# A change to a kernel

A Trainium2 kernel in raw Bass. Each change is traced through the code before it is run; then its result is given, and at the end why.

## The inputs

From the reference program:

~~~python
kernel_name = 'mk_vit_tower_cls_d1_tok_img2048_r4_5ffa75'
~~~

The reference program's inputs, by name, type and shape:

~~~text
x: float32 [8, 256, 64, 2]
cls_tok: float32 [1, 1, 512]
L0_tok_log_dt: float32 [256]
L0_tok_B_ri: float32 [256, 64, 2]
L0_tok_inv_A_real: float32 [256, 64]
L0_tok_A_imag: float32 [256, 64]
L0_attn_c_attn_w: float32 [576, 512]
L0_attn_c_attn_b: float32 [576]
L0_attn_c_proj_w: float32 [512, 512]
L0_attn_c_proj_b: float32 [512]
L0_ffn_router_w: float32 [32, 512]
L0_ffn_expert_bias: float32 [32]
L0_ffn_gate_w: float32 [32, 256, 512]
L0_ffn_up_w: float32 [32, 256, 512]
L0_ffn_down_w: float32 [32, 512, 256]
L0_ffn_shared_gate_w: float32 [256, 512]
L0_ffn_shared_up_w: float32 [256, 512]
L0_ffn_shared_down_w: float32 [512, 256]
~~~

## The kernel

This version passes the check below. Parts that the changes do not touch are left out, as marked.

~~~python
from contextlib import ExitStack
import numpy as np
import concourse.bass as bass
from concourse import mybir
NCH = 8
SEQ = 512
DM = 512
HD = 32
EPS = 1e-5
NEXP = 32
FF = 256
ALPHA = 7.0
NT = 17
# ... lines 14 to 19 left out
def exponential(V, done, out, x, t, k, scale):
# ... lines 21 to 23 left out
    LN2_LO = float(np.log(2.0)) - LN2_HI
    done(V.tensor_scalar(t, x, -88.0, 89.0, ALU.max, ALU.min))
    done(V.tensor_scalar(k, t, float(1 / np.log(2.0)), ROUND, ALU.mult, ALU.add))
    done(V.tensor_scalar(k, k, ROUND, None, ALU.subtract))
    done(V.scalar_tensor_tensor(out=t, in0=k, scalar=-LN2_HI, in1=t, op0=ALU.mult, op1=ALU.add))
    done(V.scalar_tensor_tensor(out=t, in0=k, scalar=-LN2_LO, in1=t, op0=ALU.mult, op1=ALU.add))
    done(V.tensor_scalar(scale, k, 127.0, None, ALU.add))
    done(V.tensor_scalar(scale, scale, 23, None, ALU.logical_shift_left))
# ... lines 32 to 36 left out
        done(V.scalar_tensor_tensor(out=k, in0=k, scalar=1 / fact[n], in1=t, op0=ALU.add, op1=ALU.mult))
    done(V.scalar_tensor_tensor(out=out, in0=k, scalar=1.0, in1=scale.bitcast(mybir.dt.float32), op0=ALU.add, op1=ALU.mult))
def ssm_stage(nc, T, H, at, preload):
    f32 = mybir.dt.float32
# ... lines 41 to 52 left out
    with ExitStack() as ctx:
        sb = lambda name, shape, dt=f32: ctx.enter_context(nc.sbuf_tensor(name, shape, dt))
        sem = lambda name: ctx.enter_context(nc.semaphore(name))
# ... lines 56 to 117 left out
        def _(act):
# ... lines 119 to 125 left out
            nc.scalar.copy(at["wh"][:], at["watt"][:]).then_inc(high_ready, 1)
            nc.scalar.copy(at["oh"][:], at["wo"][:]).then_inc(high_ready, 1)
# ... lines 128 to 138 left out
            bias = at["battn"]
            for b in range(2):
                for j in range(4):
                    rows = slice(32 * j, 32 * j + 32)
                    nc.scalar.activation(at["kz"][rows, b, j, 0:1], cqk[rows, 0:1], ACT.Identity, bias=bias[rows, 4:5])
            for b in range(2):
                nc.scalar.activation(at["kT"][:, b, 0:1], cqk[:, 0:1], ACT.Identity, bias=bias[:, 4:5])
            nc.scalar.activation(cv, cqk[:, 128:256], ACT.Identity, bias=bias[:, 5:6]).then_inc(cls_act, 1)
# ... lines 147 to 155 left out
        def _(dve):
# ... lines 157 to 163 left out
            V.memset(at["r2"][:], 0.0)
            V.memset(at["kT"][:, :, 1 + 2 * 128:], 0.0)
            V.memset(at["kz"][:], 0.0)
            V.memset(at["power"][:], -0.5).then_inc(zeroed, 1)
# ... lines 168 to 230 left out
            for ch in range(CHUNKS):
                n, i0 = ch % 2, ch * IC
                v, q = vb[n], qb[n]
                dve.wait_ge(low_copied, 2 * ch + 2)
                if ch == 0:
                    dve.wait_ge(zq_ready, 2)
                for k in range(3):
                    m, a = LOW << k, 1 << k
                    for r in range(2):
                        zz = zq[:, k, r, ch].unsqueeze(2).unsqueeze(3).to_broadcast([128, 2 * IC, NCH, a])
                        V.tensor_tensor(tq[:, r, :, :, 0:a],
                                        q[:].rearrange("q r i c a -> q (r i) c a")[:, :, :, 0:a], zz, ALU.mult)
                    for r in range(2):
                        zz = z[:, 3 + k, r, i0:i0 + IC].unsqueeze(1).unsqueeze(3).to_broadcast([128, 2, IC, m])
                        last = V.tensor_tensor(tv[:, r, :, :, 0:m], v[:, :, :, 0:m], zz, ALU.mult)
                    done(last)
                    re, im = slice(0, IC), slice(IC, 2 * IC)
                    V.tensor_tensor(q[:, 0, :, :, a:2 * a], tq[:, 0, re, :, 0:a], tq[:, 1, im, :, 0:a], ALU.add)
                    V.tensor_tensor(q[:, 1, :, :, a:2 * a], tq[:, 0, im, :, 0:a], tq[:, 1, re, :, 0:a], ALU.subtract)
# ... lines 250 to 257 stand in the diff
            selv = at["selv"]
            dve.wait_ge(cls_pe, 4)
            V.tensor_tensor(selv[32:48], selv[32:48], ctp[32:48, 0:128].unsqueeze(1).to_broadcast([16, 4, 128]), ALU.mult)
            V.tensor_tensor(cls, cls, at["bo"][:], ALU.add).then_inc(cls_added, 1)
            dve.wait_ge(cls_added, 1)
            V.tensor_tensor(cls, cls, cqk[:], ALU.add).then_inc(cls_added, 1)
            dve.wait_ge(cls_added, 2)
        @block.tensor
        def _(pe):
            ident, watt, wo = at["ident"], at["watt"], at["wo"]
            pe.wait_ge(cls_xn, 1)
            for kc in range(KC):
                last = nc.tensor.transpose(ctp[:, kc * 128:(kc + 1) * 128], cx[:, kc * 128:(kc + 1) * 128], ident[:])
            last.then_inc(cls_pe, 1)
            pe.wait_ge(cls_act, 1)
            for m in (4, 5):
                for kc in range(KC):
                    last = nc.tensor.matmul(cqk[:, (m - 4) * 128:(m - 3) * 128], watt[:, kc, m * 128:(m + 1) * 128],
                                            cT[:, kc, 0:128], start=(kc == 0), stop=(kc == KC - 1))
            last.then_inc(cls_pe, 1)
            pe.wait_ge(cls_act, 2)
            nc.tensor.transpose(ctp[:, 0:128], cv, ident[:]).then_inc(cls_pe, 1)
# ... lines 280 to 283 left out
                n = ch % 2
                pe.wait_ge(powers_ready, ch + 1)
                if ch >= 2:
                    pe.wait_ge(prod_taken, ch - 1)
                for i in range(IC):
                    for p in range(2):
                        h = slice(64 * p, 64 * p + 64)
                        for r in range(2):
                            last = nc.tensor.matmul(ps[n][h, i, :], qb[n][h, r, i].rearrange("q c a -> q (c a)"), vb[n][h, r, i, :],
                                                    start=(r == 0), stop=(r == 1))
                last.then_inc(prod_ready, 1)
        @block.gpsimd
        def _(pool):
            pool.wait_ge(preloaded, 16 * len(preload))
            nc.gpsimd.tensor_scalar(at["battn"][:, 0:4], at["battn"][:, 0:4], float(HD) ** -0.5, None, ALU.mult).then_inc(bias_scaled, 1)
            pool.wait_ge(zeroed, 1)
            pool.wait_ge(cls_var, 1)
            nc.gpsimd.tensor_tensor(cst[:, 9:10], cst[:, 8:9], at["power"][:], ALU.pow).then_inc(cls_rstd, 1)
            pool.wait_ge(bias_scaled, 1)
# ... lines 303 to 318 stand in the diff
    }
    tiles.update({n: ctx.enter_context(nc.sbuf_tensor("at_" + n, s, dt)) for n, (s, dt) in made.items()})
    return tiles, loads + [(H[:, NT - 1, :], T["cls"].partition_broadcast(128))]
def attention_stage(nc, T, H, inputs):
    f32, bf16, fr = mybir.dt.float32, mybir.dt.bfloat16, mybir.dt.float32r
    ALU, ACT, AX = mybir.AluOpType, mybir.ActivationFunctionType, mybir.AxisListType
    KC = DM // 128
    NB = 4
    STEPS = 2 * NB
    ITERS = NCH // NB
    GROUPS = 4 * STEPS
    NK = 1 + 2 * 128
    CLS = 2 * NCH
    SCALE = float(HD) ** -0.5
    def tp_order():
        for n in range(STEPS):
            if n % 2 == 0:
                yield from (("x", n // 2, 0), ("x", n // 2, 1), ("v", n // 2, 0))
            for j in range(4):
                g = 4 * n + j - 1
                if g >= 0:
                    yield from (("p", g, kc) for kc in range(1 + (g // 4) % 2))
                if j == 1 and n > 0:
                    yield ("r", n - 1, 0)
        yield from (("p", GROUPS - 1, 0), ("p", GROUPS - 1, 1), ("r", STEPS - 1, 0))
    TP = {use: k for k, use in enumerate(tp_order())}
    TP_USES = len(TP) // 2
    assert len(TP) % 2 == 0
    def qk_order():
        for n in range(STEPS):
            if n % 2 == 0:
                yield from (("qkv", n // 2, m) for m in range(6))
            if n > 0:
                yield from (("rb", n - 1, 0), ("pr", n - 1, 0))
        yield from (("rb", STEPS - 1, 0), ("pr", STEPS - 1, 0))
    QK = {use: k for k, use in enumerate(qk_order())}
    QK_USES = len(QK)
    with ExitStack() as ctx:
        sb = lambda name, shape, dt=f32: ctx.enter_context(nc.sbuf_tensor("at_" + name, shape, dt))
# ... lines 358 to 364 stand in the diff
        mv = sb("mv", [128, 2, 2])
        ve = sb("ve", [128, 2])
        rstd = sb("rstd", [128, 2])
        xn = sb("xn", [128, 2, DM])
        xh, xl = sb("xh", [128, KC, 256], fr), sb("xl", [128, KC, 256], fr)
        qh, ql = sb("qh", [128, 2, 4, 128], fr), sb("ql", [128, 2, 4, 128], fr)
        kh, kl = sb("kh", [128, 2, 4, NK + 1], fr), sb("kl", [128, 2, 4, NK + 1], fr)
        kp = sb("kp", [128, 2, NK + 1], fr)
        ch, cl = sb("ch", [128, 512], fr), sb("cl", [128, 512], fr)
# ... lines 374 to 380 stand in the diff
        rb = sb("rb", [128, 512])
        ctxT = sb("ctxT", [128, 512])
        S = [pb(f"S{m}", [128, 512]) for m in range(4)]
        tp = [pb(f"tp{k}", [128, 512]) for k in range(2)]
        qk = pb("qk", [128, 512])
        cx = pb("cx", [128, 512])
        banks = (qk, cx)
        var_ready, rstd_ready = sem("var_ready"), sem("rstd_ready")
        xn_ready = sem("xn_ready")
        hb_ready = sem("hb_ready")
        tp_full = [sem(f"tp_full{k}") for k in range(2)]
        tp_free = [sem(f"tp_free{k}") for k in range(2)]
        qk_full, qk_free = sem("qk_full"), sem("qk_free")
        sc_full, max_done, exp_done = sem("sc_full"), sem("max_done"), sem("exp_done")
        pg_read, p0_done = sem("pg_read"), sem("p0_done")
        rec_ready = sem("rec_ready")
        pv_done, ctx_ready = sem("pv_done"), sem("ctx_ready")
        xh_ready = sem("xh_ready")
        high_ready, keys_ready, ch_ready, ctx_split = sem("high_ready"), sem("keys_ready"), sem("ch_ready"), sem("ctx_split")
        stats, aggr = sem("stats"), sem("aggr")
        turn, dve_turn, pool_turn = sem("turn"), sem("dve_turn"), sem("pool_turn")
# ... lines 402 to 404 left out
        with nc.Block() as block:
            @block.tensor
            def _(pe):
                with pe.Fori(0, ITERS) as it:
                    def project_in(b):
                        for p in range(2):
# ... lines 411 to 413 left out
                            for kc in range(KC):
                                last = nc.tensor.transpose(tp[bank][:, kc * 128:(kc + 1) * 128],
                                                           xn[:, p, kc * 128:(kc + 1) * 128], ident[:])
# ... lines 417 to 419 left out
                            pe.wait_ge(tp_free[bank], uses + 1)
                        pe.wait_ge(ctx_ready, it * STEPS + 2 * b + (1 if b == 0 else 0))
                        for m in range(6):
                            pe.wait_ge(qk_free, it * QK_USES + QK[("qkv", b, m)] + (1 if m == 0 else 0) + 1)
                            for kc in range(KC):
                                for w_, x_ in ((wh, xh), (wh, xl), (wl, xh)):
                                    last = nc.tensor.matmul(banks[m % 2][:, 0:256],
                                                            w_[:, kc, m * 128:(m + 1) * 128], x_[:, kc, :],
                                                            start=(kc == 0 and x_ is xh and w_ is wh),
                                                            stop=(kc == KC - 1 and w_ is wl))
                            last.then_inc(qk_full, 1)
                        bank, uses = transposed(it, ("v", b, 0))
                        pe.wait_ge(qk_free, it * QK_USES + QK[("qkv", b, 5)] + 3)
                        pe.wait_ge(tp_free[bank], uses)
                        for p in range(2):
                            last = nc.tensor.transpose(tp[bank][:, 128 * p:128 * p + 128],
                                                       vT[:, 128 * p:128 * p + 128], ident[:])
                        last.then_inc(tp_full[bank], 1)
# ... lines 438 to 460 stand in the diff
                            for m in range(4):
                                last = nc.tensor.transpose(tp[bank][:, m * 128:(m + 1) * 128],
                                                           pg[:, g % 2, m, 1 + 128 * kc:129 + 128 * kc], ident[:])
                            last.then_inc(tp_full[bank], 1)
                        pe.wait_ge(tp_full[bank], uses)
                        pe.sem_inc(pg_read, 1)
                    def context(n):
                        b, p = n // 2, n % 2
                        bank, uses = transposed(it, ("r", n, 0))
                        pe.wait_ge(rec_ready, it * STEPS + n + 1)
                        pe.wait_ge(p0_done, it * GROUPS + 4 * n + 6)
                        pe.wait_ge(tp_free[bank], uses)
                        pe.sem_inc(turn, 1)
                        nc.tensor.transpose(tp[bank][:, 0:128], r2[:, n % 2, :], ident[:]).then_inc(tp_full[bank], 1)
                        for k in range(2):
                            last = max(TP[("p", 4 * n + j, kc)] for j in range(4) for kc in range(1 + p)
                                       if TP[("p", 4 * n + j, kc)] % 2 == k)
                            pe.wait_ge(tp_free[k], it * TP_USES + last // 2 + 2)
                        pe.wait_ge(ctx_ready, it * STEPS + n + 1)
                        pe.sem_inc(turn, 1)
                        for kc in range(1 + p):
                            for j in range(4):
                                nc.tensor.matmul(cx[32 * j:32 * j + 32, :], vtok[:, b % 2, kc, :], pt[:, j, n % 2 + kc, :],
                                                 start=(kc == 0), stop=False, skip_group_check=True)
# ... lines 485 to 487 left out
                        for m in range(4):
                            last = nc.tensor.matmul(cx[:, m * 128:(m + 1) * 128], selv[:, m, :], rp[:, n % 2, :],
                                                    start=False, stop=True, skip_group_check=True)
                        last.then_inc(pv_done, 1)
                        for m in range(4):
                            last = nc.tensor.matmul(qk[:, m * 128:(m + 1) * 128], selh[:, m, :], rp[:, n % 2, :],
                                                    start=(m == 0), stop=True, skip_group_check=True)
                        last.then_inc(qk_full, 1)
                    def project_out(n):
# ... lines 497 to 499 left out
                        for m in range(4):
                            for c_, o_ in ((ch, oh), (ch, ol), (cl, oh)):
                                last = nc.tensor.matmul(qk[:], c_[:, m * 128:(m + 1) * 128], o_[:, m, :],
                                                        start=(m == 0 and c_ is ch and o_ is oh), stop=(m == 3 and c_ is cl))
                        last.then_inc(qk_full, 1)
                    for n in range(STEPS):
                        if n % 2 == 0:
                            project_in(n // 2)
                        for j in range(4):
                            scores(n, j)
                            if 4 * n + j > 0:
                                transpose_probs(4 * n + j - 1)
                            if j == 1 and n > 0:
                                context(n - 1)
                            if j == 3 and n > 0:
                                project_out(n - 1)
                    transpose_probs(GROUPS - 1)
                    context(STEPS - 1)
                    project_out(STEPS - 1)
            @block.scalar
# ... lines 520 to 526 stand in the diff
                        if bank == 0:
                            act.wait_ge(tp_full[0], uses)
                            A.copy(dst, view(tp[0])).then_inc(tp_free[0], 1)
                    def project_in(b):
                        for p in range(2):
                            bank, uses = transposed(it, ("x", b, p))
                            act.wait_ge(tp_full[bank], uses)
                            A.copy(xh[:, :, 128 * p:128 * p + 128],
                                   tp[bank][:].rearrange("p (k t) -> p k t", k=KC)).then_inc(xh_ready, 1)
                        for m in range(6):
                            act.wait_ge(qk_full, it * QK_USES + QK[("qkv", b, m)] + 1)
                            src = banks[m % 2][:, 0:256]
                            if m == 0:
                                act.wait_ge(pv_done, it * STEPS + 2 * b + 1)
                            if m == 4:
                                for j in range(4):
                                    rows = slice(32 * j, 32 * j + 32)
                                    A.activation(kz[rows, b % 2, j, 1:], banks[m % 2][rows, 0:128], ACT.Identity, bias=bias[rows, 4:5])
                            if m < 4:
                                A.activation(qT[:, b % 2, m, :], src, ACT.Identity, bias=bias[:, m:m + 1],
                                             scale=SCALE).then_inc(qk_free, 1)
                            else:
                                dst = kT[:, b % 2, 1:NK] if m == 4 else vT[:]
                                A.activation(dst, src, ACT.Identity, bias=bias[:, m:m + 1]).then_inc(qk_free, 1)
                        evacuate(("v", b, 0), vtok[:, b % 2], lambda t: t[:, 0:256].rearrange("p (k d) -> p k d", k=2)[:, :, 0:HD])
                    def probs(n, j):
                        g = 4 * n + j
                        act.wait_ge(pg_read, it * GROUPS + g + 1)
# ... lines 555 to 564 stand in the diff
                        for kc in range(1 + n % 2):
                            if j == 0 and kc == 0:
                                act.wait_ge(pv_done, it * STEPS + n + 1)
                            evacuate(("p", g, kc), pt[:, j, n % 2 + kc, :], lambda t: t[:])
                    def context(n):
                        evacuate(("r", n, 0), rp[:, n % 2, :], lambda t: t[:, 0:128])
                        act.wait_ge(qk_full, it * QK_USES + QK[("rb", n, 0)] + 1)
                        act.wait_ge(ctx_ready, it * STEPS + n + 1)
                        A.copy(rb[:], qk[:]).then_inc(qk_free, 1)
                    def split_context(n):
                        act.wait_ge(ctx_ready, it * STEPS + n + 2)
                        A.copy(ch[:], ctxT[:]).then_inc(ch_ready, 1)
                    for n in range(STEPS):
                        if n % 2 == 0:
                            project_in(n // 2)
                        for j in range(4):
                            probs(n, j)
                            if 4 * n + j > 0:
                                take_probs(4 * n + j - 1)
                            if j == 1 and n > 0:
                                context(n - 1)
                            if j == 2 and n > 0:
                                split_context(n - 1)
                    take_probs(GROUPS - 1)
                    context(STEPS - 1)
                    split_context(STEPS - 1)
            @block.vector
            def _(dve):
                V = nc.vector
                def moments(tiles, count):
                    for q, h in enumerate(tiles):
                        V.bn_stats(st6[:, q, :], h).then_inc(stats, 1)
                    dve.wait_ge(stats, count)
                    dve.sem_inc(dve_turn, 1)
                    for q in range(len(tiles)):
                        V.bn_aggr(mv[:, q, :], st6[:, q, :]).then_inc(aggr, 1)
                    dve.wait_ge(aggr, count)
                    dve.sem_inc(dve_turn, 1)
# ... lines 603 to 608 stand in the diff
                dve.sem_inc(var_ready, 1)
                dve.sem_inc(tp_free[1], 1)
                dve.sem_inc(qk_free, 2)
                dve.sem_inc(ctx_ready, 1)
                with dve.Fori(0, ITERS) as it:
                    def evacuate(use, dst, view):
                        bank, uses = transposed(it, use)
                        if bank == 1:
                            dve.wait_ge(tp_full[1], uses)
                            V.tensor_copy(dst, view(tp[1])).then_inc(tp_free[1], 1)
                    def tile(b, p):
                        return H[:, bass.ds(it * (2 * NB) + 2 * b + p, 1), :].rearrange("q o d -> q (o d)")
                    def batch_moments(b):
                        k = it * (2 * NB) + 2 * b
                        dve.wait_ge(xn_ready, k + 1)
                        dve.sem_inc(dve_turn, 1)
                        moments([tile(b, 0), tile(b, 1)], k + 3)
                    def rows(b):
                        k = it * (2 * NB) + 2 * b
                        dve.wait_ge(rstd_ready, it * NB + b + 2)
                        for p in range(2):
                            if b > 0:
                                bank, uses = transposed(it, ("x", b - 1, p))
                                dve.wait_ge(tp_full[bank], uses)
                            dve.sem_inc(dve_turn, 1)
                            normalize(p, tile(b, p))
                    def first_column(g):
# ... lines 636 to 642 stand in the diff
                    def project_in(b):
                        for p in range(2):
                            bank, uses = transposed(it, ("x", b, p))
                            dve.wait_ge(xh_ready, it * (2 * NB) + 2 * b + p + 1)
                            part = xh[:, :, 128 * p:128 * p + 128]
                            V.tensor_tensor(xl[:, :, 128 * p:128 * p + 128],
                                            tp[bank][:].rearrange("p (k t) -> p k t", k=KC), part.bitcast(f32),
                                            ALU.subtract).then_inc(tp_free[bank], 1)
                        evacuate(("v", b, 0), vtok[:, b % 2], lambda t: t[:, 0:256].rearrange("p (k d) -> p k d", k=2)[:, :, 0:HD])
                    def maxima(n, j):
                        g = 4 * n + j
                        for m in range(4):
# ... lines 655 to 662 stand in the diff
                            if j == 0:
# ... lines 664 to 670 stand in the diff
                        dve.wait_ge(qk_free, it * QK_USES + QK[("rb", n, 0)] + 3)
                        dve.wait_ge(pv_done, it * STEPS + n + 3)
                        V.tensor_tensor(ctxT[:], cx[:], rb[:], ALU.mult).then_inc(ctx_ready, 1)
                    def split_context(n):
                        dve.wait_ge(ch_ready, it * STEPS + n + 1)
                        dve.sem_inc(dve_turn, 1)
                        V.tensor_tensor(cl[:], ctxT[:], ch[:].bitcast(f32), ALU.subtract).then_inc(ctx_split, 1)
                    def project_out(n):
                        k = it * STEPS + n
                        dve.wait_ge(qk_full, it * QK_USES + QK[("pr", n, 0)] + 1)
                        dve.wait_ge(hb_ready, k + 1)
                        h = H[:, bass.ds(k, 1), :].rearrange("q o d -> q (o d)")
                        V.tensor_tensor(h, h, qk[:], ALU.add).then_inc(qk_free, 1)
                    batch_moments(0)
                    rows(0)
                    for n in range(STEPS):
                        if n % 2 == 0:
                            project_in(n // 2)
# ... lines 689 to 705 left out
                    first_column(GROUPS - 1)
                    take_probs(GROUPS - 1)
# ... lines 708 to 712 left out
            def _(pool):
                P = nc.gpsimd
                def inverse_root(tiles, count):
                    pool.wait_ge(var_ready, count)
                    P.tensor_tensor(rstd[:, 0:tiles], ve[:, 0:tiles], power[:].to_broadcast([128, tiles]),
# ... lines 718 to 723 left out
                with pool.Fori(0, ITERS) as it:
# ... lines 725 to 731 left out
                    def split_keys(b):
                        pool.wait_ge(qk_free, it * QK_USES + QK[("qkv", b, 5)] + 3)
                        pool.sem_inc(pool_turn, 1)
                        P.tensor_copy(qh[:, b % 2], qT[:, b % 2, :, 128:256]).then_inc(high_ready, 1)
# ... lines 736 to 738 left out
                        P.tensor_tensor(ql[:, b % 2], qT[:, b % 2, :, 128:256], qh[:, b % 2].bitcast(f32), ALU.subtract)
# ... lines 740 to 742 left out
                        for part, k_ in enumerate((kh, kl)):
                            P.tensor_tensor(k_[:, b % 2], kp[:, part].bitcast(f32).unsqueeze(1).to_broadcast([128, 4, NK + 1]),
                                            quad[:].unsqueeze(2).to_broadcast([128, 4, NK + 1]), ALU.mult).then_inc(keys_ready, 1)
# ... lines 746 to 750 left out
def route_stage(nc, T, H, slot_info, slot_rows):
    f32, bf16, i32, u32 = mybir.dt.float32, mybir.dt.bfloat16, mybir.dt.int32, mybir.dt.uint32
    ALU, ACT, AX = mybir.AluOpType, mybir.ActivationFunctionType, mybir.AxisListType
# ... lines 754 to 756 left out
    GROUPS = [list(range(t, min(t + 4, NT))) for t in range(0, NT, 4)]
# ... lines 758 to 760 left out
    NE = NEXP
    with ExitStack() as ctx:
        sb = lambda name, shape, dt=f32: ctx.enter_context(nc.sbuf_tensor("rt_" + name, shape, dt))
        sem = lambda name: ctx.enter_context(nc.semaphore("rt_" + name))
        ident = sb("ident", [128, 128])
# ... lines 766 to 788 left out
        top = sb("top", [128, NT, 8])
# ... lines 790 to 792 left out
        mask = sb("mask", [128, NT, NE], bf16)
# ... lines 794 to 828 left out
        with nc.Block() as block:
            @block.sync
            def _(sp):
                for dst, name in ((ident[:], "ident"), (upf[:], "upper"), (iota[:], "iota"), (rowid[:], "rowid"), (isrow[:], "isrow")):
# ... lines 833 to 852 left out
            def _(pe):
                M = nc.tensor.matmul
                pe.wait_ge(in_ready, 7 * 16)
                def transpose_rows(q):
                    for t in GROUPS[q]:
# ... lines 858 to 860 left out
                        for kc in range(KC):
                            last = nc.tensor.transpose(tx[t % 2][:, 128 * kc:128 * kc + 128],
                                                       xa[:, t, 128 * kc:128 * kc + 128], ident[:])
                        last.then_inc(tx_full, 1)
                def logits(q):
                    tiles = GROUPS[q]
# ... lines 867 to 874 left out
                def transpose_logits(q):
# ... lines 876 to 878 left out
                    for k in range(len(GROUPS[q])):
                        last = nc.tensor.transpose(lt[:, NE * k:NE * k + NE], lT[:, 128 * k:128 * k + 128], ident[0:NE, 0:NE])
                    last.then_inc(lt_full, 1)
                for q in range(len(GROUPS) + 2):
                    if q < len(GROUPS):
# ... lines 884 to 886 left out
                    if 1 <= q <= len(GROUPS):
                        logits(q - 1)
                pe.wait_ge(lt_taken, len(GROUPS))
                pe.wait_ge(w_ready, 32)
                def gate_up(q):
                    tiles = GROUPS[q]
# ... lines 893 to 900 left out
                def down(q):
                    pe.wait_ge(act_ready, q + 1)
                    for k, t in enumerate(GROUPS[q]):
# ... lines 904 to 909 left out
                    pe.wait_ge(y_full, GROUPS[q][-1] + 1)
# ... lines 911 to 924 left out
                flat = mask[:].rearrange("p t e -> p (t e)")
                M(rank[0][:], upper[:], flat[:, 0:512], start=True, stop=False, skip_group_check=True)
                for d in range(1, NT - 1):
                    M(rank[0][:, NE * d:512], onesb[:], flat[:, 0:512 - NE * d], start=False, stop=(d == NT - 2),
                      skip_group_check=True)
                M(rank[1][:, 0:NE], upper[:], mask[:, NT - 1, :], start=True, stop=False, skip_group_check=True)
                for t in range(NT - 1):
                    M(rank[1][:, 0:NE], onesb[:], mask[:, t, :], start=False, stop=(t == NT - 2), skip_group_check=True)
                for t in range(NT):
                    last = M(rank[1][:, NE:2 * NE], onesb[:], mask[:, t, :], start=False, stop=(t == NT - 1),
                             skip_group_check=True)
# ... lines 936 to 947 left out
                for k in range(2):
                    last = M(rowp[0:1, 128 * k:128 * k + 128], infoc[:, k:k + 1], ident[:], start=(k == 0), stop=True,
                             skip_group_check=True)
                last.then_inc(row_full, 1)
            @block.scalar
            def _(act):
                A = nc.scalar
                for q in range(len(GROUPS) + 2):
                    if q < len(GROUPS):
                        for t in GROUPS[q]:
                            act.wait_ge(tx_full, t + 1)
                            A.copy(xT[:, :, 128 * t:128 * t + 128],
                                   tx[t % 2][:].rearrange("p (k t) -> p k t", k=KC)).then_inc(tx_taken, 1)
                    if q >= 2:
                        tiles = GROUPS[q - 2]
                        act.wait_ge(lt_full, q - 1)
                        A.copy(L[:, tiles[0]:tiles[-1] + 1, :].rearrange("p t e -> p (t e)"),
                               lt[:, 0:NE * len(tiles)]).then_inc(lt_taken, 1)
                    if 1 <= q <= len(GROUPS):
                        n = 128 * len(GROUPS[q - 1])
                        act.wait_ge(lg_full, q)
                        A.copy(lT[:, 0:n], lg[0:NE, 0:n]).then_inc(lg_taken, 1)
                for q, tiles in enumerate(GROUPS):
                    n = 128 * len(tiles)
                    act.wait_ge(gate_ready, q + 1)
                    A.activation(sil[:, :, 0:n], gc[:, :, 0:n], ACT.Silu).then_inc(silu_ready, 1)
                    if q == 0:
                        act.wait_ge(sp_ready, 1)
                        A.activation(score[:].rearrange("p t e -> p (t e)"), w[2][:].rearrange("p t e -> p (t e)"),
                                     ACT.Sqrt).then_inc(root_ready, 1)
            @block.vector
            def _(dve):
# ... lines 980 to 1014 left out
                def clipped(q):
                    n = 128 * len(GROUPS[q])
# ... lines 1017 to 1030 left out
                def add_shared(q, half):
                    for t in GROUPS[q][2 * half:2 * half + 2]:
# ... lines 1033 to 1043 left out
                dve.wait_ge(lt_taken, len(GROUPS))
                e, s, s2, p = (flat(x) for x in w)
                scale = flat(w[2]).bitcast(i32)
                done(V.scalar_tensor_tensor(out=e, in0=flat(L), scalar=-1.0, in1=flat(L), op0=ALU.mult, op1=ALU.min))
                exponential(V, done, e, e, s, p, scale)
# ... lines 1049 to 1088 left out
                V.tensor_copy(mask[:], w[3][:]).then_inc(mask_ready, 1)
                done(V.tensor_tensor(w[1][:], w[3][:], score[:], ALU.mult))
                done(V.tensor_reduce(out=tsum[:].rearrange("p t o -> p (t o)"), in_=w[1][:], axis=AX.X, op=ALU.add))
# ... lines 1092 to 1102 left out
                for k in range(5):
# ... lines 1104 to 1106 left out
                    src, dst = dst, (tmp_ if dst is end_ else end_)
# ... lines 1108 to 1115 left out
                for k in range(4):
                    done(V.tensor_tensor(w[1][:], w[0][:], pick[:, :, k, :], ALU.mult))
                    done(V.tensor_reduce(out=pos[:, :, k:k + 1].rearrange("p t o -> p (t o)"), in_=w[1][:], axis=AX.X, op=ALU.add))
# ... lines 1119 to 1133 left out
                V.tensor_reduce(out=infoc[:, 0:1], in_=info[:, 0, :], axis=AX.X, op=ALU.add)
                V.tensor_reduce(out=infoc[:, 1:2], in_=info[:, 2, :], axis=AX.X, op=ALU.add).then_inc(info_ready, 1)
# ... lines 1136 to 1159 left out
                V.tensor_reduce(out=infor[:, 4, 0:1], in_=infor[:, 3, :].rearrange("o (g f) -> o g f", f=UN)[:, :, 0],
                                axis=AX.X, op=ALU.add)
# ... lines 1162 to 1187 left out
def expert_stage(nc, T, slot_info, slot_rows):
    f32, i32 = mybir.dt.float32, mybir.dt.uint32
# ... lines 1190 to 1195 left out
    with ExitStack() as ctx:
        sb = lambda name, shape, dt=f32: ctx.enter_context(nc.sbuf_tensor("ex_" + name, shape, dt))
        sem = lambda name: ctx.enter_context(nc.semaphore("ex_" + name))
        ident = sb("ident", [128, 128])
# ... lines 1200 to 1211 left out
        pb = lambda name: ctx.enter_context(nc.psum_tensor("ex_" + name, [128, 512], f32))
# ... lines 1213 to 1230 left out
        with nc.Block() as block:
            @block.sync
            def _(sp):
                sp.dma_start(ident[:], T["ident"]).then_inc(ident_ready, 16)
                def load(slot, n):
                    expert = sp.value_load(slot_info[0:1, bass.ds(slot * 4, 1)], min_val=0, max_val=NEXP - 1)
                    first = sp.value_load(slot_info[0:1, bass.ds(slot * 4 + 1, 1)], min_val=0, max_val=1)
                    buf = sp.value_load(slot_info[0:1, bass.ds(slot * 4 + 2, 1)], min_val=0, max_val=WBUF - 1)
                    sp.dma_start(wt[:, bass.ds(buf * WCOLS, WCOLS)],
                                 T["wexp"][bass.ds(expert, 1), :, :].rearrange("o p n -> p (o n)"),
                                 cond=first).then_inc(w_ready[n % UN], 16)
# ... lines 1242 to 1259 left out
            def _(pe):
                M = nc.tensor.matmul
                def transpose_rows(n, count):
                    pe.wait_ge(tx_taken, count)
                    pe.sem_inc(pe_turn, 1)
                    for kc in range(KC):
                        last = nc.tensor.transpose(tx[:, 128 * kc:128 * kc + 128], xg[n % 4][:, 128 * kc:128 * kc + 128], ident[:])
# ... lines 1267 to 1285 left out
                with pe.Fori(0, ITERS) as it:
                    with used(pe, it):
                        base = weights(it * UN)
                        for n in range(UN):
# ... lines 1290 to 1298 left out
                            for c in range(FC):
                                last = nc.tensor.transpose(ta[:, 128 * c:128 * c + 128], act_[:, 128 * c:128 * c + 128], ident[:])
# ... lines 1301 to 1312 left out
            def _(act):
                A = nc.scalar
# ... lines 1315 to 1317 left out
                with act.Fori(0, ITERS) as it:
                    with used(act, it):
                        for n in range(UN):
                            s = it * UN + n
                            act.wait_ge(gate_ready, s + 1)
                            A.activation(sil[:], gc[:], ACT.Silu).then_inc(silu_ready, 1)
                            act.wait_ge(ta_full, s + 1)
                            A.copy(actT[:].rearrange("p c t -> p (c t)"), ta[:, 0:FF]).then_inc(ta_taken, 1)
# ... lines 1326 to 1328 left out
                            A.activation(ys[n][:], yb[n % 2][:], ACT.Copy, scale=share[:, n:n + 1]).then_inc(y_ready, 1)
# ... lines 1330 to 1351 left out
            def _(pool):
                P = nc.gpsimd
                def gather(slot, n, count):
# ... lines 1355 to 1357 left out
                    P.indirect_dma_start(xg[n % 4][:], None, T["x2"], bass.IndirectOffsetOnAxis(ap=gidx[n % 4][:], axis=0)
# ... lines 1359 to 1377 left out
                with pool.Fori(0, ITERS) as it:
                    with used(pool, it):
                        for n in range(UN):
# ... lines 1381 to 1384 left out
                            P.indirect_dma_start(T["acc"], bass.IndirectOffsetOnAxis(ap=sidx[n % 2][:], axis=0), ys[n][:],
# ... lines 1386 to 1400 left out
def build(nc, T):
    f32, u32, i32 = mybir.dt.float32, mybir.dt.uint32, mybir.dt.int32
    T["hs"] = nc.dram_tensor("ssm_rows", (128, 128, 64), f32).ap()
    T["x2"] = nc.dram_tensor("x2_rows", (TOKENS + 128, DM + NEXP), f32).ap()
    with ExitStack() as ctx:
        slot_info = ctx.enter_context(nc.sbuf_tensor("slot_info", [1, 4 * 128], i32))
        slot_rows = ctx.enter_context(nc.sbuf_tensor("slot_rows", [128, NS], u32))
        with nc.sbuf_tensor("H", [128, NT, DM], f32) as H:
            with ExitStack() as inputs_ctx:
                inputs, loads = attention_inputs(nc, inputs_ctx, T, H)
                ssm_stage(nc, T, H, inputs, loads)
                attention_stage(nc, T, H, inputs)
            route_stage(nc, T, H, slot_info, slot_rows)
        expert_stage(nc, T, slot_info, slot_rows)
def laid_out(x, cls_tok, L0_tok_log_dt, L0_tok_B_ri, L0_tok_inv_A_real, L0_tok_A_imag, L0_attn_c_attn_w, L0_attn_c_attn_b,
# ... lines 1416 to 1419 left out
    par = np.stack([L0_tok_inv_A_real, L0_tok_A_imag, L0_tok_B_ri[..., 0], L0_tok_B_ri[..., 1]])
    wt, b = chunks(L0_attn_c_attn_w.T), L0_attn_c_attn_b
    k, v = slice(DM, DM + HD), slice(DM + HD, DM + 2 * HD)
    selh = np.zeros((128, 4, 128), np.float32)
    for j in range(4):
        for m in range(4):
            selh[4 * j + m, m, 32 * j:32 * j + 32] = 1.0
    gu = np.concatenate([L0_ffn_gate_w, L0_ffn_up_w], axis=1)
    gu = gu.reshape(NEXP, 2 * FF, DM // 128, 128).transpose(0, 3, 2, 1).reshape(NEXP, 128, -1)
    dn = L0_ffn_down_w.reshape(NEXP, DM, FF // 128, 128).transpose(0, 3, 2, 1).reshape(NEXP, 128, -1)
    row, col = np.arange(128)[:, None], np.arange(128)[None, :]
    return {
        "ssm_par": par.reshape(4, 2, 128, 64).transpose(1, 3, 0, 2).reshape(128, 4, 128),
        "log_dt": L0_tok_log_dt.reshape(2, 128),
        "c_ri": x.reshape(NCH, 2, 128, 64, 2).transpose(1, 3, 4, 2, 0).reshape(128, 2, 128 * NCH),
        "watt": np.concatenate([wt[:, :, 0:DM]] + [wt[:, :, k]] * 4 + [wt[:, :, v]] * 4, axis=2),
        "battn": np.concatenate([b[:DM].reshape(4, 128).T, np.tile(b[k], 4)[:, None], np.tile(b[v], 4)[:, None]], axis=1),
        "wo": chunks(L0_attn_c_proj_w.T),
        "bo": L0_attn_c_proj_b.reshape(1, DM),
        "cls": cls_tok.reshape(1, DM),
# ... lines 1440 to 1446 stand in the diff
        "rowid": row.astype(np.float32),
        "isrow": (row < NCH).astype(np.float32),
        "router": chunks(L0_ffn_router_w.T),
        "ebias": L0_ffn_expert_bias.reshape(1, NEXP),
        "sgu": chunks(np.concatenate([L0_ffn_shared_gate_w, L0_ffn_shared_up_w], axis=0).T),
        "sdn": chunks(L0_ffn_shared_down_w.T),
        "wexp": np.concatenate([gu, dn], axis=2),
    }
def kernel(**inputs):
    import concourse.bacc as bacc
    from concourse.bass_utils import run_bass_kernel_spmd
    arrays = {f"in_{n}_dram": np.ascontiguousarray(a) for n, a in laid_out(**{n: np.asarray(a) for n, a in inputs.items()}).items()}
    nc = bacc.Bacc("TRN2", target_bir_lowering=False, num_devices=1)
    T = {n[3:-5]: nc.dram_tensor(n, a.shape, mybir.dt.from_np(a.dtype), kind="ExternalInput").ap() for n, a in arrays.items()}
    T["acc"] = nc.dram_tensor("out_dram", (TOKENS + 128, DM), mybir.dt.float32, kind="ExternalOutput").ap()
    build(nc, T)
    r = run_bass_kernel_spmd(nc, [arrays], core_ids=[0])
    rows = r.results[0]["out_dram"]
    return np.concatenate([rows[256 * NCH:TOKENS].reshape(NCH, 1, DM), rows[:256 * NCH].reshape(NCH, 256, DM)], axis=1)
~~~

## The check

Each version is built for the chip and then run in the instruction-level simulator with its race detector on. The run must end, and the outputs must be finite and agree with the reference within bounds. A version can fail by a data race, a semaphore race, a deadlock, NaN or inf, wrong values, a read of memory that it has not written, or a refusal by the build. The simulator fills memory that was never written with NaN and refuses most reads of bytes that still belong to an earlier tile.

## Change 1, to the kernel above

~~~diff
--- before.py
+++ after.py
@@ -250,8 +250,6 @@
                     V.tensor_tensor(v[:, 0, :, m:2 * m], tv[:, 0, 0, :, 0:m], tv[:, 1, 1, :, 0:m], ALU.subtract)
                     done(V.tensor_tensor(v[:, 1, :, m:2 * m], tv[:, 0, 1, :, 0:m], tv[:, 1, 0, :, 0:m], ALU.add))
                 dve.sem_inc(powers_ready, 1)
-            V.tensor_copy(at["identb"][:], at["ident"][:])
-            V.tensor_copy(at["maskb"][:], at["mask"][:])
             dve.wait_ge(high_ready, 2)
             V.tensor_tensor(at["wl"][:], at["watt"][:], at["wh"][:].bitcast(f32), ALU.subtract)
             V.tensor_tensor(at["ol"][:], at["wo"][:], at["oh"][:].bitcast(f32), ALU.subtract)
@@ -303,16 +301,16 @@
 def attention_inputs(nc, ctx, T, H):
     shapes = {
         "watt": [128, DM // 128, 6 * 128], "wo": [128, DM // 128, DM], "battn": [128, 6], "bo": [128, DM],
-        "ident": [128, 128], "mask": [128, 128],
+        "ident": [128, 128], "mask": [128, 1 + 2 * 128],
         "selh": [128, 4, 128],
         "selv": [128, 4, 128],
         "quad": [128, 4],
     }
     tiles = {n: ctx.enter_context(nc.sbuf_tensor("at_" + n, s, mybir.dt.float32)) for n, s in shapes.items()}
     loads = [(t[:], T[n].partition_broadcast(128) if n == "bo" else T[n]) for n, t in tiles.items()]
-    f32, bf16, fr = mybir.dt.float32, mybir.dt.bfloat16, mybir.dt.float32r
+    f32, fr = mybir.dt.float32, mybir.dt.float32r
     made = {
-        "identb": ([128, 128], bf16), "maskb": ([128, 128], bf16), "power": ([128, 1], f32),
+        "power": ([128, 1], f32),
         "wh": ([128, DM // 128, 6 * 128], fr), "wl": ([128, DM // 128, 6 * 128], fr),
         "oh": ([128, DM // 128, DM], fr), "ol": ([128, DM // 128, DM], fr),
         "kz": ([128, 2, 4, 1 + 128], f32), "kT": ([128, 2, 2 + 2 * 128], f32), "r2": ([128, 2, 128], f32),
@@ -358,7 +356,7 @@
         pb = lambda name, shape, dt=f32: ctx.enter_context(nc.psum_tensor("at_" + name, shape, dt))
         sem = lambda name: ctx.enter_context(nc.semaphore("at_" + name))
         bias, bo, ident, selh, selv, quad = (inputs[n] for n in ("battn", "bo", "ident", "selh", "selv", "quad"))
-        identb, maskb, power = (inputs[n] for n in ("identb", "maskb", "power"))
+        mask, power = inputs["mask"], inputs["power"]
         wh, wl, oh, ol = (inputs[n] for n in ("wh", "wl", "oh", "ol"))
         kz, kT, r2 = (inputs[n] for n in ("kz", "kT", "r2"))
         st6 = sb("st6", [128, 2, 6])
@@ -374,7 +372,8 @@
         qT = sb("qT", [128, 2, 4, 256])
         vT = sb("vT", [128, 256])
         vtok = sb("vtok", [128, 2, 2, HD])
-        nmax = sb("nmax", [128, 4])
+        nmax = sb("nmax", [128, 2, 4])
+        sm = inputs["watt"][:].rearrange("q k d -> q (k d)")[:, 0:8 * NK].rearrange("q (g m k) -> q g m k", g=2, m=4)
         pg = sb("pg", [128, 2, 4, NK])
         pt = sb("pt", [128, 4, 3, 512])
         rp = sb("rp", [128, 2, 128])
@@ -438,23 +437,22 @@
                     def scores(n, j):
                         b, p, g = n // 2, n % 2, 4 * n + j
                         for m in range(4):
-                            pe.wait_ge(exp_done, it * (4 * GROUPS) + 4 * g + m + 1)
+                            pe.wait_ge(max_done, it * (4 * GROUPS) + 4 * g + m + 1)
                             if p == 1 and j == 0 and m == 0:
                                 pe.wait_ge(keys_ready, it * (2 * NB) + 2 * b + 2)
                             pe.sem_inc(turn, 1)
                             keys = 129 if p == 0 else NK
                             if p == 0:
-                                nc.tensor.matmul(S[m][:, 0:keys], qT[:, b % 2, m, 0:128], kz[:, b % 2, j, :],
-                                                 start=True, stop=False, skip_group_check=True)
+                                last = nc.tensor.matmul(S[m][:, 0:keys], qT[:, b % 2, m, 0:128], kz[:, b % 2, j, :],
+                                                        start=True, stop=True)
                             else:
                                 for q_, k_ in ((qh, kh), (qh, kl), (ql, kh)):
-                                    nc.tensor.matmul(S[m][:, 0:keys + 1], q_[:, b % 2, m, :], k_[:, b % 2, j, :],
-                                                     start=(q_ is qh and k_ is kh), stop=False, skip_group_check=True)
-                            nc.tensor.matmul(S[m][:, keys - 128:keys], identb[:], maskb[:], start=False, stop=True,
-                                             skip_group_check=True).then_inc(sc_full, 1)
+                                    last = nc.tensor.matmul(S[m][:, 0:keys + 1], q_[:, b % 2, m, :], k_[:, b % 2, j, :],
+                                                            start=(q_ is qh and k_ is kh), stop=(q_ is ql))
+                            last.then_inc(sc_full, 1)
                     def transpose_probs(g):
                         n, j = divmod(g, 4)
-                        pe.wait_ge(exp_done, it * (4 * GROUPS) + 4 * g + 8)
+                        pe.wait_ge(exp_done, it * (4 * GROUPS) + 4 * g + 12)
                         for kc in range(1 + n % 2):
                             bank, uses = transposed(it, ("p", g, kc))
                             pe.wait_ge(tp_free[bank], uses)
@@ -520,7 +518,7 @@
             def _(act):
                 A = nc.scalar
                 act.sem_inc(tp_free[0], 1)
-                act.sem_inc(exp_done, 4)
+                act.sem_inc(exp_done, 8)
                 with act.Fori(0, ITERS) as it:
                     def evacuate(use, dst, view):
                         bank, uses = transposed(it, use)
@@ -555,10 +553,11 @@
                         act.wait_ge(p0_done, it * GROUPS + g + 1)
                         for m in range(4):
                             keys = 129 if n % 2 == 0 else NK
-                            act.wait_ge(max_done, it * (4 * GROUPS) + 4 * g + m + 1)
+                            act.wait_ge(max_done, it * (4 * GROUPS) + 4 * g + m + 5)
                             if m == 0 and j == 0:
                                 act.wait_ge(pv_done, it * STEPS + n + 1)
-                            A.activation(pg[:, g % 2, m, 0:keys], S[m][:, 0:keys], ACT.Exp, bias=nmax[:, m:m + 1],
+                            A.activation(pg[:, g % 2, m, 0:keys], sm[:, g % 2, m, 0:keys], ACT.Exp, scale=-1.0,
+                                         bias=nmax[:, g % 2, m:m + 1],
                                          accum_out=r2[:, n % 2, 4 * j + m:4 * j + m + 1]).then_inc(exp_done, 1)
                     def take_probs(g):
                         n, j = divmod(g, 4)
@@ -603,6 +602,7 @@
                     V.tensor_scalar(ve[:, 0:len(tiles)], mv[:, 0:len(tiles), 1], 1.0, EPS, ALU.mult, ALU.add).then_inc(var_ready, 1)
                 def normalize(q, h):
                     V.tensor_scalar(xn[:, q, :], h, mv[:, q, 0:1], rstd[:, q:q + 1], ALU.subtract, ALU.mult).then_inc(xn_ready, 1)
+                dve.sem_inc(max_done, 4)
                 dve.sem_inc(stats, 1)
                 dve.sem_inc(aggr, 1)
                 dve.sem_inc(xn_ready, 1)
@@ -636,7 +636,7 @@
                         n, j = divmod(g, 4)
                         if j == 0:
                             dve.wait_ge(pv_done, it * STEPS + n + 1)
-                        dve.wait_ge(exp_done, it * (4 * GROUPS) + 4 * g + 8)
+                        dve.wait_ge(exp_done, it * (4 * GROUPS) + 4 * g + 12)
                         dve.sem_inc(dve_turn, 1)
                         V.tensor_copy(r2[:, n % 2, 32 + 4 * j:36 + 4 * j],
                                       pg[:, g % 2, :, 0:1].rearrange("q m o -> q (m o)")).then_inc(p0_done, 1)
@@ -655,8 +655,10 @@
                             keys = 129 if n % 2 == 0 else NK
                             dve.wait_ge(sc_full, it * (4 * GROUPS) + 4 * g + m + 1)
                             dve.wait_ge(exp_done, it * (4 * GROUPS) + 4 * g + m + 1)
-                            V.tensor_reduce(out=nmax[:, m:m + 1], in_=S[m][:, 0:keys], axis=AX.X, op=ALU.max,
-                                            negate=True).then_inc(max_done, 1)
+                            first = NK - keys
+                            dve.sem_inc(dve_turn, 1)
+                            V.tensor_tensor_reduce(sm[:, g % 2, m, 0:keys], S[m][:, 0:keys], mask[:, first:first + keys],
+                                                   -1.0, 3.0e38, ALU.add, ALU.min, nmax[:, g % 2, m:m + 1]).then_inc(max_done, 1)
                     def take_probs(g):
                         n, j = divmod(g, 4)
                         for kc in range(1 + n % 2):
@@ -664,7 +666,7 @@
                                 dve.wait_ge(pv_done, it * STEPS + n + 1)
                             evacuate(("p", g, kc), pt[:, j, n % 2 + kc, :], lambda t: t[:])
                     def reciprocals(n):
-                        dve.wait_ge(exp_done, it * (4 * GROUPS) + 16 * n + 16 + 4)
+                        dve.wait_ge(exp_done, it * (4 * GROUPS) + 16 * n + 16 + 8)
                         V.reciprocal(r2[:, n % 2, 0:16], r2[:, n % 2, 0:16]).then_inc(rec_ready, 1)
                     def context(n):
                         evacuate(("r", n, 0), rp[:, n % 2, :], lambda t: t[:, 0:128])
@@ -1440,7 +1442,7 @@
         "selh": selh,
         "quad": (row // 32 == np.arange(4)).astype(np.float32),
         "selv": np.roll(selh, 32, axis=0),
-        "mask": np.where(col <= row, 0.0, -3e38).astype(np.float32),
+        "mask": np.concatenate([np.zeros((128, 129), np.float32), np.where(col <= row, 0.0, -3e38).astype(np.float32)], axis=1),
         "ident": np.eye(128, dtype=np.float32),
         "upper": (row < col).astype(np.float32),
         "iota": np.broadcast_to(col, (128, 128)).astype(np.float32),
~~~

### Trace

1. Hunks in order.
   - ssm DVE: the copies into `identb` and `maskb` go.
   - `attention_inputs`: `mask` grows from [128,128] to [128,257]; `identb` and `maskb` leave `made`; the name `bf16` goes.
   - `attention_stage` names: `mask` is taken directly.
   - Buffers: `nmax` becomes [128,2,4]; `sm` is a view of `watt`.
   - PE `scores`: waits on `max_done`; the mask matmul goes; `sc_full` moves to the last score matmul. `transpose_probs` waits +12.
   - ACT: `exp_done` seed 4 to 8; `max_done` wait +5; Exp reads `sm` with scale -1.
   - DVE: `max_done` seed 4; `first_column` +12; `maxima` uses `tensor_tensor_reduce`; `reciprocals` +8.
   - Host: `mask` is 129 zero columns followed by the causal block.

2. Removed names. Does any printed line still use `identb`, `maskb` or the dropped `bf16`? The only readers were the deleted mask matmul, and the whole of `made` is visible with only `f32` and `fr`. `attention_stage` defines its own `bf16`. The deleted copies carried no wait or increment; `dve.wait_ge(high_ready, 2)` still precedes the `wl` and `ol` subtractions. Nothing dangles.

3. Who writes `mask` before DVE reads it? `loads` pairs each tile with `T[n]`, both now [128,257], and Pool has `pool.wait_ge(preloaded, 16 * len(preload))` in the ssm stage. The list keeps its length. The attention stage is a later block that already consumes `ident`, `selh`, `wh` and `wl` made in the first one. The DMA is finished by then.

4. `sm` on top of `watt`. Bounds: `watt` has 4·768 = 3072 floats per partition and the view takes 8·257 = 2056, so indices [2,4,257] fit. Is `watt` still live? Its printed readers are the ACT copy into `wh`, the PE cls matmuls and the DVE `wl` subtraction, all in the ssm stage. Attention projections use `wh` and `wl`, and its input list does not take `watt` for anything else. Stale or unwritten reads: DVE writes `0:keys` and Exp reads the same `0:keys` of the same `g % 2, m`. It closes.

5. Mask alignment. For p=0, keys=129, `first`=128: mask columns 128..256, one zero then 128 causal columns, matching the old `S[m][:, 1:129]`. For p=1, keys=257, `first`=0: 129 zeros then causal columns 129..256, matching the old `keys - 128:keys`. The padded column 257 of the float32r matmul is written but not read.

6. Arithmetic. With scale -1.0, `sm` = -(S+mask); min from 3.0e38 gives -max. Exp computes `-sm + nmax` = S + mask - max, the old quantity. A masked entry is about 3e38, below the fp32 maximum, and S is absorbed in it. Exp of about -3e38 gives zero. No inf arises, and column 0 is always unmasked, so the row sum is positive.

7. Operand legality. The DVE instruction has one PSUM input (`S`) and one SBUF input (`mask`); the Trainium skill's PSUM page allows at most one PSUM tensor input for VectorE. Outputs are fp32 in SBUF, all at partition 0; with only one SBUF input, the two-SBUF-input quadrant hazard does not arise. The argument order out, in0, in1, scale, scalar, op0, op1, accumulator is consistent with the values; the Trainium skill does not say it.

8. PE against DVE on `S[m]`. After DVE finishes (g,m), `max_done` = 4+4g+m+1. PE for g=0, m=0 needs 1, met by the seed; g=1, m=0 needs 5, reached by (0,0). At g=31, m=3 it needs 128, reached by (30,3). At it=1, g=0, m=0 it needs 129, reached by (31,0) = 4+124+1. ACT no longer reads `S`, so the release point is right. DVE reads after `sc_full`, incremented by the group's last matmul, and the TensorE page says matmuls complete in program order. No bank is shared at once.

9. DVE against ACT on `sm` and `nmax`. Exp (g,m) leaves `exp_done` = 8+4g+m+1. DVE's wait 4g+m+1 at g=0,1 is met by the seed (g=1, m=3 needs 8). At g=2, m=0 it needs 9, reached by exp (0,0), the former user of slot 0. At it=1, g=0 it needs 129, reached by exp (30,0): 8+120+1. Parity agrees. ACT waits 4g+m+5, exactly DVE (g,m). Each slot has both directions ordered.

10. Other `exp_done` thresholds. Group g complete is 8+4g+4 = 4g+12: `transpose_probs` and `first_column` match. `reciprocals(n)`: last group 4n+3 gives 8+16n+16, matching. The old +4/+8 forms with seed 4 shifted uniformly.

11. Does the weaker coupling lose an order? `qT` and `kz` are overwritten by ACT after it has executed Exp of earlier groups, each behind `max_done` and so behind `sc_full`. Pool's `qh`/`kh` writes follow `qk_free` of batch b, whose PE matmuls come after the older scores. `pg` reuse rests on `pg_read` and `p0_done`; `r2` and `pt` on `pv_done`; `ctxT` on `ch_ready` and `ctx_split`. None used the removed exp-to-PE edge. Some surrounding DVE call lines are left out, but they are unchanged.

12. Deadlock. PE scores and DVE maxima now wait for earlier events than before, while every other wait names the same event. The added `dve_turn` increment follows two satisfied waits and has no shown waiter. No cycle is created.

13. Group checks and space. With p=0 the single matmul starts and stops its group; p=1 starts at (qh,kh) and stops at `ql`, consecutive in one bank. Space: mask 1028 replaces 512+256+256 = 1024 bytes, and `nmax` gains 16. Printed tiles, `H` included, come to about 202,000 bytes plus small ones, some 8 KiB under 208 KiB.

14. Weighing. The riskiest access is DVE's overwrite of `sm[:, g % 2, m]` while ACT may still read it; `dve.wait_ge(exp_done, it * (4 * GROUPS) + 4 * g + m + 1)` with the seed of 8 closes it. What remains is the unstated builder form of `tensor_tensor_reduce`. The forecast is that the version passes.

Verdict before the run: it passes the check (chance of passing: 88 in 100).

### Result

The version passed the check. It also gave the right result on a Trainium2 chip.

## Why change 1 passed

A near version was refused by the build:

~~~text
AssertionError: ran out of SBUF while allocating tensor at_ctxT (dt.float32[128, 512]); need 2048B, have 1888B (base=227456, top=229344)
  line 1463, in kernel: build(nc, T)
  line 1413, in build: attention_stage(nc, T, H, inputs)
  line 381, in attention_stage: ctxT = sb("ctxT", [128, 512])
  line 355, in <lambda>: sb = lambda name, shape, dt=f32: ctx.enter_context(nc.sbuf_tensor("at_" + name, shape, dt))
~~~

From that version to this one:

~~~diff
--- before.py
+++ after.py
@@ -374,5 +374,5 @@
         vtok = sb("vtok", [128, 2, 2, HD])
         nmax = sb("nmax", [128, 2, 4])
-        sm = sb("sm", [128, 2, 4, NK])
+        sm = inputs["watt"][:].rearrange("q k d -> q (k d)")[:, 0:8 * NK].rearrange("q (g m k) -> q g m k", g=2, m=4)
         pg = sb("pg", [128, 2, 4, NK])
         pt = sb("pt", [128, 4, 3, 512])
@@ -657,4 +657,5 @@
                             dve.wait_ge(exp_done, it * (4 * GROUPS) + 4 * g + m + 1)
                             first = NK - keys
+                            dve.sem_inc(dve_turn, 1)
                             V.tensor_tensor_reduce(sm[:, g % 2, m, 0:keys], S[m][:, 0:keys], mask[:, first:first + keys],
                                                    -1.0, 3.0e38, ALU.add, ALU.min, nmax[:, g % 2, m:m + 1]).then_inc(max_done, 1)
~~~

The tightest place is SBUF space. The allocator's message, not a skill page, gives the rule: a tile must fit between base and top. The near version gave `sm` its own tile, 2·4·257·4 = 8224 bytes, and was refused at `at_ctxT`: 2048 needed, 229344 − 227456 = 1888 left.

Here `sm` is a view, `inputs["watt"][:]...[:, 0:8 * NK]`. Taking 8224 off that base gives 219232; `ctxT` then ends at 221280, with 8064 bytes left.

The view is sound by the code. It takes 2056 of `watt`'s 3072 floats, and the printed readers of `watt` (the `wh` copy, the class-token matmuls, the `wl` subtraction) all belong to the ssm stage. Attention projects from `wh` and `wl`.

Inside attention, `dve.wait_ge(exp_done, it * (4 * GROUPS) + 4 * g + m + 1)` with a seed of 8 holds each overwrite until the Exp two groups earlier has completed. ACT's wait at `4 * g + m + 5`, with `max_done` seeded at 4, orders write before read.

The near version also lacked `dve.sem_inc(dve_turn, 1)` in `maxima`. The build stopped before any run, so what that line prevents is not run.

The trace in hindsight. The forecast was right. Step 4 closed the reuse of `watt`, and step 13 the space. Its margin of some 8 KiB agrees with the 8064 bytes worked back from the message, though it did not name the view as what saves them.



Steps 7 and 14 left the operand form of `tensor_tensor_reduce` to inference; the pass and the correct chip result settle it. Step 11 relied partly on left-out DVE call lines. Step 12 found no shown waiter for `dve_turn`; its purpose stays open.

To carry over. When a change adds a staging buffer to a nearly full SBUF by viewing an older tile, add up the bytes a separate tile would need, then check the view's bounds and that every printed reader of the old contents finishes before the first overwrite.
